# Graph message passing: node MLP, edge messages, windowed sums, residual output

A Trainium2 kernel in raw Bass, and a series of changes to it. Each change is traced through the code, then its result is given.

After a node-side MLP has filled `u_tab` and `v_tab`, the kernel works through the edges in groups of 512, four tiles of 128. For each group Pool gathers rows of `u_tab`, SP loads a 42-row window of `v_tab`, DVE builds the one-hot operands `hot_t` and `hot`, and PE forms `s_ps` alternately in banks 4 and 5. ACT copies that into `st_sb`, DVE multiplies it with the spread basis, PE and ACT take the product through `z_ps` and `t_ps` in bank 6, and PE sums the group into `seg_ps` in bank 7, which DVE adds to a window of `acc`. The stages of one group lie in successive steps on each engine, and counting semaphores such as `hot_t_ready`, `s_ready`, `st_ready`, `hot_ready`, `seg_ready` and `acc_done` order them. A second path under `Else` serves graphs whose groups do not fit a window.

## The inputs

The reference program's inputs, by name, type and shape:

~~~text
x: float32 [6250, 64]
src: int32 [200000]
dst: int32 [200000]
edge_attr_8: float32 [200000, 8]
L0_gnn_pp_W1: float32 [64, 64]
L0_gnn_pp_b1: float32 [64]
L0_gnn_pp_W2: float32 [64, 64]
L0_gnn_pp_b2: float32 [64]
L0_gnn_pi_W1: float32 [128, 64]
L0_gnn_pi_b1: float32 [64]
L0_gnn_pi_W2: float32 [64, 64]
L0_gnn_pi_b2: float32 [64]
L0_gnn_pi_W3: float32 [64, 512]
L0_gnn_ii_W1: float32 [64, 64]
L0_gnn_ii_b1: float32 [64]
L0_gnn_ii_W2: float32 [64, 64]
L0_gnn_ii_b2: float32 [64]
~~~

## The kernel

This version passes the check below. Parts that the changes do not touch are left out, as marked.

~~~python
from contextlib import ExitStack
import numpy as np
import concourse.bass as bass
from concourse import mybir
def program(nc, x, src, dst, edge_attr, pp_W1, pp_b1, pp_W2, pp_b2, pi_W1, pi_b1, pi_W2, pi_b2, pi_W3,
            ii_W1, ii_b1, ii_W2, ii_b2, out, u_tab, v_tab, loc_tab):
    f32, i32, u32, bf16 = mybir.dt.float32, mybir.dt.int32, mybir.dt.uint32, mybir.dt.bfloat16
    ALU, ACT, AX = mybir.AluOpType, mybir.ActivationFunctionType, mybir.AxisListType
    N, D = x.shape
    E, NB = edge_attr.shape
    P = 128
    EPS = 1e-5
    NPP = 50
    NP = N // NPP
    PAIRS = NPP // 2
    CHUNKS = [(q, min(4, PAIRS - q)) for q in range(0, PAIRS, 4)]
    NC = len(CHUNKS)
    HALF = 24
    X_CUTS = [0, 8, 24, 50]
    ON_ACT = (5, 6)
    SHARES = (slice(0, 112), slice(112, NP))
    TILES = 4
    GE = P * TILES
    FULL = E // GE
    PART = (E - FULL * GE) // TILES
    NG = FULL + 1
    RB = 4
    RQ = -(-NG // RB)
    W = P // 3
    BW = 512
    NBLK = -(-N // BW)
    F = NB * D
    FC = F // P
    NBT = TILES * NB
    QT = P // TILES
    UR = 8
    VR = 4
    HR = 4
    BR = 8
    BT = 4
    PIECE = 16
    PIECES = -(-FULL // PIECE)
    LD = 8
    UN = UR
    EARLY = N // 5 * 4
    EPP, LPP = EARLY // NP, (N - EARLY) // NP
    SLICE = 7
    BATCHES = -(-EPP // SLICE)
    LATE_G = NG - 33
    Y_STEP = LATE_G + 6
    LOOP_END = Y_STEP // UN * UN
    TURN = NG - 4
    assert EPP * NP == EARLY and LPP * NP == N - EARLY and LPP == 10 and Y_STEP + 4 * BATCHES < NG + 4
    assert NP * NPP == N and PART * TILES + FULL * GE == E and F == FC * P and NG <= PIECE * PIECES
    assert 3 * NB <= QT == 32 and UN % BR == 0 and 2 * D == P and RQ <= P
    ctx = ExitStack()
    with ctx:
        def sb(name, shape, dt=f32):
            return ctx.enter_context(nc.sbuf_tensor(name, shape, dt))
        def sem(name):
            return ctx.enter_context(nc.semaphore(name))
        def sems(name, n):
            return [sem(f"{name}{i}") for i in range(n)]
        x_sb = sb("x_sb", [NP, NPP * D])
        basis = sb("basis", [P, NG * NBT])
        src_e = sb("src_e", [P, NG * TILES], i32)
        loc_e = sb("loc_e", [P, NG * TILES])
        dst_e = loc_e[:, :].bitcast(i32)
        base_row = sb("base_row", [1, NG], i32)
        acc_all = sb("acc_all", [P, NBLK * BW])
        acc = acc_all[0:D + 1, :]
        ident = sb("ident", [P, P])
        ident_b = sb("ident_b", [P, P], bf16)
        iota_f = sb("iota_f", [P, BW])
        iota_i = sb("iota_i", [P, 2], i32)
        iota_p = sb("iota_p", [P, 3])
        iota_8 = sb("iota_8", [P, 1])
        spread = sb("spread", [P, NB, D], bf16)
# ... lines 79 to 113 left out
        b2row = sb("b2row", [1, D])
        uvw = sb("uvw", [P, 2, P])
        stats = sb("stats", [NP, 7, NPP])
        rowst = sb("rowst", [RQ, 5, RB])
        span1 = sb("span1", [1, 2])
        ones1 = sb("ones1", [1, P])
        zero1 = sb("zero1", [P, 1])
        dst_raw = sb("dst_raw", [RQ, RB, GE], i32)
        loc_rows = sb("loc_rows", [RQ, RB, TILES, P], bf16)
        a_t = acc_all[:, 0:PAIRS * NP]
        def v_part(c):
            start = PAIRS * NP + 12 * D * c if c < 4 else 12 * D * (c - 4)
            return acc_all[0:NP, start:start + 3 * D * CHUNKS[c][1]].bitcast(bf16).rearrange(
                "p (i w d) -> p i w d", w=3, d=D)
        h_t = st_sb[:, :, 0:4 * NP]
        u_out = basis[0:NP, 8 * PIECE * NBT:8 * PIECE * NBT + NPP * D].rearrange("p (i d) -> p i d", d=D)
        v_rest = loc_bc[0:NP].rearrange("p r e -> p (r e)").bitcast(f32).rearrange("p (r i d) -> p r i d", r=2, d=D)
        node_area = o_sb[0:NP, :, :, :].rearrange("p a c e -> p (a c e)")
        xn = node_area[:, 0:NPP * D].rearrange("p (i d) -> p i d", d=D)
        bn = node_area[:, NPP * D:NPP * (D + 6)].rearrange("p (i s) -> p i s", s=6)
        spread_ps = ctx.enter_context(nc.psum_tensor("spread_ps", [P, TILES, FC * P], f32))
        bank = [spread_ps[:, i, :] for i in range(TILES)] + [
            ctx.enter_context(nc.psum_tensor(f"bank{i}", [P, 512], f32))[:, :] for i in range(TILES, 8)]
        s_ps = [bank[4][:, 0:2 * P], bank[5][:, 0:2 * P]]
        z_ps, t_ps = bank[6][:, 0:2 * P], bank[6][:, 2 * P:2 * P + TILES * D]
        seg_ps = bank[7][0:D + 1, 0:W]
        y_area = bank[7][0:NP, D:D + SLICE * D]
        blk_ps = bank[7][0:D + 1, :]
        x_in = sems("x_in", len(X_CUTS) - 1)
        w1_in = sem("w1_in")
        w2_in = sem("w2_in")
        weights_in = sem("weights_in")
        padded = sem("padded")
        consts = sem("consts")
        rows_in = sem("rows_in")
        first = sem("first")
        var_made = sem("var_made")
        sq_done = sem("sq_done")
# ... lines 152 to 174 left out
        flag_ready = sem("flag_ready")
        base_read = sem("base_read")
        loc_ps = sem("loc_ps")
        acc_zero = sem("acc_zero")
        held = sem("held")
        ld = sems("ld", LD)
        last_in = sem("last_in")
        cols_in = sem("cols_in")
        u_in = sems("u_in", UR)
        v_in = sems("v_in", VR)
        loc_in = sems("loc_in", VR)
        part1 = sem("part1_")
        part1r = sem("part1r")
        part2 = sem("part2_")
        part3 = sem("part3_")
        loc_ready = sem("loc_ready")
        hot_t_ready = sem("hot_t_ready")
        hot_ready = sem("hot_ready")
        s_ready = sem("s_ready")
        st_ready = sem("st_ready")
        turned = sem("turned")
        spread_ready = sem("spread_ready")
        o_ready = sem("o_ready")
        z_ready = sem("z_ready")
        tt_ready = sem("tt_ready")
        t_ps_ready = sem("t_ps_ready")
        t_ready = sem("t_ready")
        seg_ready = sem("seg_ready")
        acc_done = sem("acc_done")
        g_idx = sem("g_idx")
# ... lines 205 to 223 left out
        def nodes_of(c):
            q0, n = CHUNKS[c]
            return slice(2 * q0, 2 * (q0 + n)), 2 * n
        def ld_count(k):
            return 32 * (k // LD + 1)
        N_WEIGHTS = 8
        STEPS = range(NG + 5)
        def slices_of(b):
            return range(SLICE * b, min(SLICE * b + SLICE, EPP))
        def has(g):
            return 0 <= g < NG
        def store_late(eng, b, some):
            cols = slice(b * LPP // 2 * D, (b + 1) * LPP // 2 * D)
            ol = out[EARLY:N, :].rearrange("(p i) d -> p (i d)", i=LPP)
            eng.dma_start(ol[some, cols], x_sb[some, EPP * D:][:, cols]).then_inc(stored, 16)
        @block.sync
        def _(sp):
# ... lines 241 to 250 left out
            def cut_of(k):
                return slice(k * PIECE, min((k + 1) * PIECE, FULL))
            def load_src(k):
                sp.dma_start(src_to[:, cut_of(k), :], ids(src)[:, cut_of(k), :]).then_inc(ld[k % LD], 16)
            def load_basis(k):
                sp.dma_start(bv[:, cut_of(k), :], edges[:, cut_of(k), :]).then_inc(ld[k % LD], 16)
            def load_last():
                sp.dma_start(src_e[0:PART, FULL * TILES:], rest(src)).then_inc(last_in, 16)
                sp.dma_start(basis[0:PART, FULL * NBT:], edge_attr[FULL * GE:E, :].rearrange(
                    "(p j) b -> p (j b)", j=TILES)).then_inc(last_in, 16)
# ... lines 261 to 270 left out
            sp.dma_start(dst_raw[:, 0:RB - 1, :], dst[0:whole * GE].rearrange(
                "(b q e) -> q b e", b=RB - 1, e=GE)).then_inc(rows_in, 16)
            sp.dma_start(dst_raw[0:FULL - whole, RB - 1, :], dst[whole * GE:FULL * GE].rearrange(
                "(q e) -> q e", e=GE)).then_inc(rows_in, 16)
            sp.dma_start(dst_raw[FULL - whole:FULL - whole + 1, RB - 1, 0:E - FULL * GE],
                         dst[FULL * GE:E].rearrange("(q e) -> q e", q=1)).then_inc(rows_in, 16)
            load_basis(0)
            load_src(0)
# ... lines 279 to 287 left out
            def store_v():
                for c in range(NC):
                    i, n = nodes_of(c)
                    if c == 3:
                        sp.wait_ge(loc_made, 1)
                        sp.dma_start(loc_tab.rearrange("(b q) e -> q b e", b=RB),
                                     loc_rows[:, :, :, :].rearrange("q b j p -> q b (j p)")).then_inc(loc_stored, 16)
                    sp.wait_ge(v_ready, c + 1)
                    for some in SHARES:
                        sp.dma_start(v_v[some, i, :], v_part(c)[some].rearrange("p i w d -> p i (w d)")
                                     ).then_inc(v_stored, 16)
                sp.wait_ge(v_stored, 32 * NC)
                sp.wait_ge(loc_stored, 16)
                sp.wait_ge(u_stored, 32 * NC)
            sp.wait_ge(base_read, 1)
            sp.wait_ge(flag_ready, 1)
            is_fast = sp.value_load(fast[0:1, 0:1], min_val=0, max_val=1)
            def load_x():
                sides = [(0, EPP, x[0:EARLY, :]), (EPP, NPP, x[EARLY:N, :])]
                for lo, hi, of in sides:
                    for some in SHARES:
                        sp.dma_start(x_sb[some, lo * D:hi * D], of.rearrange("(p i) d -> p (i d)", i=hi - lo)[some, :]
                                     ).then_inc(x_again, 16)
            oe = out[0:EARLY, :].rearrange("(p i) d -> p (i d)", i=EPP)
            def store_early(lo, hi):
                cols = slice(lo * D, hi * D)
                for some in SHARES:
                    sp.dma_start(oe[some, cols], x_sb[some, cols]).then_inc(stored, 16)
            def store_rest():
                sp.wait_ge(y_ready, BATCHES)
                store_early(4 * SLICE, EPP)
                for b in range(2):
                    sp.wait_ge(y_ready, BATCHES + b + 1)
                    store_late(sp, b, SHARES[0])
                sp.wait_ge(stored, 128)
            with sp.If(is_fast):
                store_v()
                for n in range(NG):
                    if has(n):
                        g = n
                        k = g // PIECE + 2
                        if g % PIECE == 0 and k < PIECES:
                            if k >= LD:
                                sp.wait_ge(part1, k - LD + 1)
                            load_src(k)
                            load_basis(k)
                        if g == (PIECES - 2) * PIECE:
                            load_last()
                        if g == PIECE // 2:
                            load_x()
                        if g == NG - 6:
                            sp.wait_ge(y_ready, 4)
                            store_early(0, 4 * SLICE)
                        start = sp.value_load(base_row[0:1, g:g + 1], min_val=0, max_val=N - W)
                        if g >= VR:
                            sp.wait_ge(hot_t_ready, g - VR + 1)
                        sp.dma_start(loc_bc[0:3 * W, g % VR, :], loc_tab[g:g + 1, :].to_broadcast(
                            [3 * W, GE])).then_inc(loc_in[g % VR], 16)
                        if g >= VR:
                            sp.wait_ge(s_ready, g - VR + 1)
                        sp.dma_start(v_win[:, g % VR, :], v_tab[bass.ds(start, W), :, :].rearrange("n w d -> w n d")
                                     ).then_inc(v_in[g % VR], 16)
                store_rest()
            with sp.Else():
                store_v()
                for k in range(PIECES):
                    if k >= LD:
                        sp.wait_ge(ld[k % LD], ld_count(k - LD))
                    if k >= 2:
                        load_src(k)
                        load_basis(k)
                    sp.dma_start(dst_to[:, cut_of(k), :], ids(dst)[:, cut_of(k), :]).then_inc(cols_in, 16)
                load_last()
                sp.dma_start(dst_e[0:PART, FULL * TILES:], rest(dst)).then_inc(cols_in, 16)
                load_x()
                sp.wait_ge(y_ready, 4)
                store_early(0, 4 * SLICE)
                store_rest()
        @block.gpsimd
        def _(pool):
            nc.gpsimd.memset(w1[:], 0.0)
            nc.gpsimd.memset(dst_raw[:, RB - 1, :], N)
            pool.drain().then_inc(padded, 1)
            nc.gpsimd.memset(ident[:], 0.0)
            pool.drain()
            nc.gpsimd.affine_select(out=ident[:], in_=ident[:], compare_op=ALU.not_equal, fill=1.0, base=0,
                                    pattern=[[-1, P]], channel_multiplier=1)
# ... lines 375 to 377 left out
            nc.gpsimd.iota(iota_i[:, 0:1], pattern=[[0, 1]], base=0, channel_multiplier=1)
            pool.drain().then_inc(consts, 1)
            nc.gpsimd.iota(iota_f[:], pattern=[[1, BW]], base=0, channel_multiplier=0,
                           allow_small_or_imprecise_dtypes=True)
            nc.gpsimd.memset(b_parts[:], 0.0)
            nc.gpsimd.memset(t_sb[:], 1.0)
            nc.gpsimd.memset(basis[:, FULL * NBT:], 0.0)
            nc.gpsimd.memset(src_e[:, FULL * TILES:], 0)
            nc.gpsimd.memset(dst_e[:, FULL * TILES:], N)
            pool.drain().then_inc(consts, 1)
            pool.wait_ge(flag_ready, 1)
            is_fast = pool.value_load(fast[0:1, 0:1], min_val=0, max_val=1)
            with pool.If(is_fast):
                pool.wait_ge(u_stored, 32 * NC)
                for g in range(NG):
                    k = g // PIECE
                    if g == FULL:
                        pool.wait_ge(last_in, 32)
                    if g % PIECE == 0:
                        pool.wait_ge(ld[k % LD], ld_count(k))
                    if g >= UR:
                        pool.wait_ge(s_ready, g - UR + 1)
                    for j in range(TILES):
                        pool.indirect_dma_start(
                            out=u_rows[:, g % UR, j, :], out_offset=None, in_=u_tab[:, :],
                            in_offset=bass.IndirectOffsetOnAxis(
                                ap=src_e[:, g * TILES + j:g * TILES + j + 1].bitcast(u32), axis=0),
                        ).then_inc(u_in[g % UR], 16)
            with pool.Else():
                pool.wait_ge(u_stored, 32 * NC)
                pool.wait_ge(v_stored, 32 * NC)
                v_lines = v_tab.rearrange("n w d -> n (w d)")
                with pool.Fori(0, NG) as g:
                    pool.wait_ge(g_idx, g + 1)
                    pool.sem_inc(held, 1)
                    for j in range(TILES):
                        pool.indirect_dma_start(
                            out=u_rows[:, 0, j, :], out_offset=None, in_=u_tab[:, :],
                            in_offset=bass.IndirectOffsetOnAxis(ap=idx_u[:, j:j + 1].bitcast(u32), axis=0),
                        ).then_inc(g_rows, 16)
                        pool.indirect_dma_start(
                            out=v_rows[:, j, :, :].rearrange("p w d -> p (w d)"), out_offset=None, in_=v_lines,
                            in_offset=bass.IndirectOffsetOnAxis(ap=idx_v[:, j:j + 1].bitcast(u32), axis=0),
                        ).then_inc(g_rows, 16)
        @block.scalar
        def _(act):
            twice = lambda v: v.rearrange("(a p c) -> a p c", a=1, c=1).to_broadcast([2, D, 1])
            for dest, source in [
                (wraw[:, 0, :], pp_W2), (wraw[:, 1:3, :], pi_W1.rearrange("(h k) d -> k h d", h=2)),
# ... lines 427 to 433 left out
            def root(h):
                i = (slice(0, HALF), slice(HALF, NPP))[h]
                act.wait_ge(var_made, h + 1)
                nc.scalar.activation(stats[:, 4, i], stats[:, 3, i], ACT.Sqrt).then_inc(sq_done, 1)
            def norm(c, h):
                act.wait_ge(scales, h + 1)
                i, n = nodes_of(c)
                for k in range(i.start, i.stop):
                    last = nc.scalar.activation(xn[:, k, :], x3[:, k, :], ACT.Identity, bias=stats[:, 6, k:k + 1],
                                                scale=stats[:, 5, k:k + 1])
                last.then_inc(normed_a, 1)
            def relu(c):
                n = CHUNKS[c][1] * NP
                act.wait_ge(ht_ps_ready, c + 1)
                if c >= 2:
                    act.wait_ge(a_ps_ready, c - 1)
                nc.scalar.activation(h_t[:, c % 2, 0:n], bank[c % 2][:, 0:n], ACT.Relu).then_inc(ht_ready, 1)
            def tanh(c):
                q0, n = CHUNKS[c]
                act.wait_ge(a_ps_ready, c + 1)
                nc.scalar.activation(a_t[:, q0 * NP:(q0 + n) * NP], bank[2 + c % 2][:, 0:n * NP], ACT.Tanh,
                                     bias=b1col[:, 0:1]).then_inc(a_ready, 1)
# ... lines 456 to 480 left out
            def v_one(c):
                n = 2 * CHUNKS[c][1]
                act.wait_ge(v_ps_ready, c + 1)
                nc.scalar.copy(v_part(c)[:, :, 0, :],
                               bank[c % 4][0:NP, 0:n * D].rearrange("p (i d) -> p i d", d=D)).then_inc(v_first, 1)
            def v_two(c):
                n = 2 * CHUNKS[c][1]
                act.wait_ge(v_rested, c + 1)
                nc.scalar.copy(v_part(c)[:, :, 1, :], v_rest[:, c % 2, 0:n, :]).then_inc(v_second, 1)
            def places(b):
                return nc.scalar.activation(loc_rows[:, b, :, :].rearrange("q a (j e) -> q a j e", j=TILES),
                                            dst_raw[:, b, :].rearrange("q (a e j) -> q a j e", a=TILES, j=TILES),
                                            ACT.Identity, bias=rowst[:, 4, b:b + 1])
            act.wait_ge(rows_done, 1)
            for c in range(NC + 1):
# ... lines 496 to 501 left out
                if c == RB - 1:
                    act.drain().then_inc(loc_made, 1)
                if c == 1:
                    act.wait_ge(wprep_pe, 4)
# ... lines 506 to 511 left out
            act.wait_ge(v_stored, 32 * NC)
            nc.scalar.copy(acc, zero1[0:D + 1, 0:1].to_broadcast([D + 1, NBLK * BW])).then_inc(acc_zero, 1)
            act.wait_ge(flag_ready, 1)
            is_fast = act.value_load(fast[0:1, 0:1], min_val=0, max_val=1)
            def tanh_z(r):
                return nc.scalar.activation(tt_sb[:, r, :], z_ps, ACT.Tanh, bias=z_bias[:, 0:1])
            def copy_t(r):
                return nc.scalar.copy(t_sb[:, r, :, 0:D].rearrange("p (h q) c -> p q h c", h=2),
                                      t_ps.rearrange("p (q h c) -> p q h c", q=2, h=2))
            def copy_st(r):
                tiles = st_sb[:, r, :].rearrange("p (a q j e) -> p j q a e", a=TILES, q=2, j=2)
                for j in range(2):
                    part = slice(j * D, (j + 1) * D)
                    for h in range(2):
                        last = nc.scalar.activation(tiles[h * D:(h + 1) * D, j], s_ps[r][part].rearrange(
                            "p (q a e) -> p q a e", q=2, a=TILES), ACT.Identity, bias=s_bias[part, 0:1])
                return last
            def make_s(n):
                act.wait_ge(s_ready, n + 1)
                if has(n - 2):
                    act.wait_ge(o_ready, n - 1)
                copy_st(n % 2).then_inc(st_ready, 1)
            def make_t(g):
                act.wait_ge(z_ready, g + 1)
                if g >= 2:
                    act.wait_ge(t_ps_ready, g - 1)
                tanh_z(g % 2).then_inc(tt_ready, 1)
                act.wait_ge(t_ps_ready, g + 1)
                if g >= 2:
                    act.wait_ge(seg_ready, g - 1)
                copy_t(g % 2).then_inc(t_ready, 1)
            def store_rest():
                for b in range(2):
                    act.wait_ge(y_ready, BATCHES + b + 1)
                    store_late(act, b, SHARES[1])
# ... lines 547 to 555 left out
            with act.Else():
                with act.Fori(0, NG) as g:
                    act.wait_ge(g_ps, g + 1)
                    copy_st(0)
                    act.drain().then_inc(g_st, 1)
                    act.wait_ge(g_z, g + 1)
                    tanh_z(0).then_inc(g_tt, 1)
# ... lines 563 to 566 left out
        def _(dve):
            x3 = x_sb[:, :].rearrange("p (i d) -> p i d", d=D)
            def bn_stats(i):
                for k in i:
                    last = nc.vector.bn_stats(bn[:, k, :], x3[:, k, :])
                return last
# ... lines 573 to 585 left out
            def scale(h):
                i = (slice(0, HALF), slice(HALF, NPP))[h]
                dve.wait_ge(sq_done, h + 1)
                nc.vector.reciprocal(stats[:, 5, i], stats[:, 4, i])
                dve.drain()
                nc.vector.scalar_tensor_tensor(out=stats[:, 6, i], in0=stats[:, 0, i], scalar=-1.0,
                                               in1=stats[:, 5, i], op0=ALU.mult, op1=ALU.mult).then_inc(scales, 1)
# ... lines 593 to 600 left out
            def u_copy(c):
                i, n = nodes_of(c)
                dve.wait_ge(u_ps_ready, c + 1)
                nc.vector.tensor_copy(u_out[:, i, :], bank[4 + c % 2][0:NP, 0:n * D].rearrange(
                    "p (i d) -> p i d", d=D)).then_inc(u_ready, 1)
# ... lines 606 to 653 left out
            nc.vector.tensor_scalar(spread[:], iota_f[:, 0:NB].unsqueeze(2).to_broadcast([P, NB, D]),
                                    iota_8[:, 0:1], None, ALU.is_equal).then_inc(made, 1)
            u_copy(4)
            u_copy(5)
# ... lines 658 to 665 left out
            dve.drain()
            nc.vector.tensor_scalar(fast[:], span1[:, 0:1], float(W), None, ALU.is_lt).then_inc(flag_ready, 1)
            nc.vector.tensor_copy(base_row[:], bank[2][0:1, 0:NG]).then_inc(base_read, 1)
            dve.wait_ge(flag_ready, 1)
            is_fast = dve.value_load(fast[0:1, 0:1], min_val=0, max_val=1)
            def v_less(c):
                n = 2 * CHUNKS[c][1]
                dve.wait_ge(v_first, c + 1)
                if c >= 2:
                    dve.wait_ge(v_ready, c - 1)
                nc.vector.tensor_tensor(v_rest[:, c % 2, 0:n, :], bank[c % 4][0:NP, 0:n * D].rearrange(
                    "p (i d) -> p i d", d=D), v_part(c)[:, :, 0, :], ALU.subtract).then_inc(v_rested, 1)
            def v_three(c):
                n = 2 * CHUNKS[c][1]
                dve.wait_ge(v_second, c + 1)
                nc.vector.tensor_tensor(v_part(c)[:, :, 2, :], v_rest[:, c % 2, 0:n, :], v_part(c)[:, :, 1, :],
                                        ALU.subtract).then_inc(v_ready, 1)
# ... lines 683 to 687 left out
            def products(r):
                return nc.vector.tensor_tensor(
                    o_sb[:, r, :, :].rearrange("p c (j e) -> p j c e", j=TILES),
                    st_sb[:, r, :].rearrange("p (j e) -> p j e", j=TILES).unsqueeze(2).to_broadcast(
                        [P, TILES, FC, P]),
                    spread_ps[:, :, :].rearrange("p j (c e) -> p j c e", c=FC), ALU.mult)
            def span_of(k):
                return min(PIECE, NG - k * PIECE)
            def parts_of(k):
                return b_parts[:, k % 2 * PIECE:k % 2 * PIECE + span_of(k), :, :]
            def rest_of(k):
                return b_rest[:, 0:span_of(k), :, :]
            def basis_of(k):
                return basis[:, k * PIECE * NBT:(k * PIECE + span_of(k)) * NBT].rearrange(
                    "p (g t b) -> p g t b", t=TILES, b=NB)
            def split_first(k):
                dve.wait_ge(ld[k % LD], ld_count(k))
                if k == PIECES - 1:
                    dve.wait_ge(last_in, 32)
                if k >= 2:
                    dve.wait_ge(turned, (k - 1) * (PIECE // BT))
                nc.vector.tensor_copy(parts_of(k)[:, :, :, 0:NB], basis_of(k)).then_inc(part1, 1)
            def split_less(k):
                dve.wait_ge(part1, k + 1)
                nc.vector.tensor_tensor(rest_of(k), basis_of(k), parts_of(k)[:, :, :, 0:NB], ALU.subtract
                                        ).then_inc(part1r, 1)
            def split_second(k):
                dve.wait_ge(part1r, k + 1)
                nc.vector.tensor_copy(parts_of(k)[:, :, :, NB:2 * NB], rest_of(k)).then_inc(part2, 1)
            def split_third(k):
                dve.wait_ge(part2, k + 1)
                nc.vector.tensor_tensor(parts_of(k)[:, :, :, 2 * NB:3 * NB], rest_of(k),
                                        parts_of(k)[:, :, :, NB:2 * NB], ALU.subtract).then_inc(part3, 1)
            def turn(m):
                g = m * BT
                dve.wait_ge(part3, g // PIECE + 1)
                if g >= BR:
                    dve.wait_ge(spread_ready, g - BR + BT)
                nc.vector.transpose(
                    bt_sb[:, g % BR:g % BR + BT, :].rearrange("p g e -> p (g e)"),
                    b_parts[:, g % (2 * PIECE):g % (2 * PIECE) + BT, :, :].rearrange("p g t q -> p (g t q)")
                ).then_inc(turned, 1)
            def places():
                dve.wait_ge(loc_ps, 1)
                for a in range(TILES):
                    last = nc.vector.tensor_copy(loc_e[:, :].rearrange("p (g a) -> p a g", a=TILES)[:, a],
                                                 bank[4 + a][:, 0:NG])
                last.then_inc(loc_ready, 1)
            def pick_t(g):
                dve.wait_ge(loc_in[g % VR], 16 * (g // VR + 1))
                if g >= 2:
                    dve.wait_ge(s_ready, g - 1)
                nc.vector.tensor_scalar(hot_t[:, g % 2, :], loc_bc[0:3 * W, g % VR, :], iota_p[0:3 * W, 0:1], None,
                                        ALU.is_equal).then_inc(hot_t_ready, 1)
            def add_early(b):
                cols = slice(slices_of(b).start * D, slices_of(b).stop * D)
                dve.wait_ge(y_ps, b + 1)
                nc.vector.tensor_tensor(x_sb[:, cols], x_sb[:, cols], y_area[:, 0:len(slices_of(b)) * D], ALU.add
                                        ).then_inc(y_ready, 1)
            def add_late():
                for b in range(2):
                    cols = slice((EPP + b * LPP // 2) * D, (EPP + (b + 1) * LPP // 2) * D)
                    dve.wait_ge(y_ps, BATCHES + b + 1)
                    nc.vector.tensor_tensor(x_sb[:, cols], x_sb[:, cols], bank[b][0:NP, 0:LPP // 2 * D], ALU.add
                                            ).then_inc(y_ready, 1)
            with dve.If(is_fast):
                split_first(0)
                split_less(0)
                split_second(0)
                split_third(0)
                turn(0)
                places()
                pick_t(0)
                for n in STEPS:
                    if n == 4:
                        dve.wait_ge(acc_zero, 1)
                    if has(n - 4):
                        g = n - 4
                        start = dve.value_load(base_row[0:1, g:g + 1], min_val=EARLY if g >= LATE_G else 0,
                                               max_val=N - W)
                        window = acc_all[0:D + 1, bass.ds(start, W)]
                        if g >= 1:
                            dve.wait_ge(acc_done, g)
                        dve.wait_ge(seg_ready, g + 1)
                        nc.vector.tensor_tensor(window, window, seg_ps, ALU.add).then_inc(acc_done, 1)
                    b = (n - Y_STEP) // 4 - 1
                    if n >= Y_STEP + 4 and n % 4 == Y_STEP % 4 and b < BATCHES:
                        dve.wait_ge(x_again, 64)
                        add_early(b)
                    k = n // PIECE + 1
                    if k < PIECES:
                        if n % PIECE == 6:
                            split_first(k)
                        if n % PIECE == 8:
                            split_less(k)
                        if n % PIECE == 10:
                            split_second(k)
                        if n % PIECE == 12:
                            split_third(k)
                    if n % BT == 2 and has(n + 2):
                        turn((n + 2) // BT)
                    if has(n + 1):
                        pick_t(n + 1)
                    if has(n - 2):
                        g = n - 2
                        if g == 0:
                            dve.wait_ge(loc_ready, 1)
                        if g >= HR:
                            dve.wait_ge(seg_ready, g - HR + 1)
                        nc.vector.tensor_tensor(
                            hot[:, g % HR, :, :],
                            loc_e[:, g * TILES:(g + 1) * TILES].unsqueeze(2).to_broadcast([P, TILES, W]),
                            iota_f[:, 0:W].unsqueeze(1).to_broadcast([P, TILES, W]),
                            ALU.is_equal).then_inc(hot_ready, 1)
                    if has(n - 1):
                        g = n - 1
                        dve.wait_ge(st_ready, g + 1)
                        if g >= 2:
                            dve.wait_ge(z_ready, g - 1)
                        dve.wait_ge(spread_ready, g + 1)
                        products(g % 2).then_inc(o_ready, 1)
                add_late()
            with dve.Else():
# ... lines 811 to 815 left out
                dve.sem_inc(g_seg, 1)
                with dve.Fori(0, NG) as g:
                    nc.vector.tensor_copy(idx_u[:], src_e[:, bass.ds(g * TILES, TILES)])
                    nc.vector.tensor_copy(dcur[:], dst_e[:, bass.ds(g * TILES, TILES)])
                    for a in range(TILES):
                        for j in range(TILES):
                            nc.vector.tensor_copy(dhot[QT * j:QT * (j + 1), a:a + 1],
                                                  dst_e[QT * a:QT * (a + 1), bass.ds(g * TILES + j, 1)])
                    values = basis[:, bass.ds(g * NBT, NBT)].rearrange("p (t b) -> p t b", b=NB)
                    parts = b_parts[:, 0, :, :]
                    left = b_rest[:, 0, :, :]
                    nc.vector.tensor_copy(parts[:, :, 0:NB], values)
                    dve.drain()
                    nc.vector.tensor_scalar(idx_v[:], dcur[:], float(N - 1), None, ALU.min).then_inc(g_idx, 1)
                    nc.vector.tensor_tensor(left, values, parts[:, :, 0:NB], ALU.subtract)
                    dve.drain()
# ... lines 832 to 846 left out
                    with dve.Fori(0, NBLK) as blk:
# ... lines 848 to 857 left out
                        dve.drain()
                dve.drain().then_inc(acc_ready, 1)
                dve.wait_ge(x_again, 64)
                for b in range(BATCHES):
# ... lines 862 to 864 left out
        def _(pe):
            TWICE = (slice(0, D), slice(D, P))
            def transposes(c):
# ... lines 868 to 870 left out
                else:
                    pe.wait_ge(normed_v, len([k for k in range(c) if k not in ON_ACT]) + 1)
                if c >= 2:
                    pe.wait_ge(ht_ready, c - 1)
# ... lines 875 to 896 left out
            def u_rows_of(c):
                pe.wait_ge(a_ready, c + 1)
                if c == 0:
                    pe.wait_ge(wprep_act, 3)
                if c >= 2:
                    pe.wait_ge(u_ready, c - 1)
                layer2(c, 0, bank[4 + c % 2]).then_inc(u_ps_ready, 1)
            def v_rows_of(c):
                if c >= 4:
                    pe.wait_ge(v_rested, c - 3)
                layer2(c, 1, bank[c % 4]).then_inc(v_ps_ready, 1)
            def warm(n):
                for _ in range(n):
                    nc.tensor.matmul(bank[7][:, 0:P], ident[:], ident[:], start=True, stop=True)
# ... lines 911 to 984 left out
            is_fast = pe.value_load(fast[0:1, 0:1], min_val=0, max_val=1)
            def has_group(n, u, lag, first, last_pass):
                if first:
                    return u >= lag
                return not last_pass or n + u - lag < NG
            def sum_v(u):
                for q in range(2):
                    for j in range(2):
                        tile = 2 * q + j
                        nc.tensor.matmul(
# ... lines 995 to 997 left out
                            start=(q == 0), stop=False)
            def place_rows(rows, r, alone):
                for q in range(2):
                    last = nc.tensor.matmul(s_ps[r][:, q * P:(q + 1) * P],
                                            rows[:, 2 * q:2 * q + 2, :].rearrange("p j k -> p (j k)"), ident[:],
                                            start=alone and q == 0, stop=(q == 1))
                return last
# ... lines 1005 to 1012 left out
            def z_group(r):
                for c in range(FC):
                    for h in range(2):
                        last = nc.tensor.matmul(z_ps[h * D:(h + 1) * D, 0:2 * P], g_sb[:, c, :],
                                                o_sb[:, r, c, 2 * h * P:(2 * h + 2) * P],
                                                start=(c == 0), stop=(c == FC - 1))
                return last
            def t_transposes(r):
                for q in range(2):
                    last = nc.tensor.transpose(t_ps[:, q * P:(q + 1) * P], tt_sb[:, r, q * P:(q + 1) * P], ident[:])
                return last
            early = acc[:, 0:EARLY].rearrange("c (p i) -> c i p", i=EPP)
            late = acc[:, EARLY:N].rearrange("c (p i) -> c i p", i=LPP)
            def y_slice(to, sums):
                for part in (slice(0, D), slice(D, NP)):
                    last = nc.tensor.matmul(to[part, :], sums[:, part], w_out[:], start=True, stop=True)
                return last
            def y_early(b, r):
                i = slices_of(b)
                for k in i[2 * r:2 * r + 2]:
                    last = y_slice(y_area[:, (k - i.start) * D:(k - i.start + 1) * D], early[:, k, :])
                    if k == i.stop - 1:
                        last.then_inc(y_ps, 1)
            def y_late():
                for b in range(2):
                    for i in range(LPP // 2):
                        last = y_slice(bank[b][0:NP, i * D:(i + 1) * D], late[:, b * LPP // 2 + i, :])
                    last.then_inc(y_ps, 1)
            def step(n, u, first, last_pass):
                def of(lag):
                    return has_group(n, u, lag, first, last_pass)
                def seen(lag, more=0):
                    return n + (u - lag + 1 + more)
                def newest():
                    pe.wait_ge(v_in[u % VR], n * (16 // VR) + 16 * (u // VR + 1))
                    pe.wait_ge(hot_t_ready, seen(0))
                    if of(2):
                        pe.wait_ge(st_ready, seen(2))
                    sum_v(u)
                    pe.wait_ge(u_in[u], n * (64 // UR) + 64)
                    place_rows(u_rows[:, u, :, :], u % 2, False).then_inc(s_ready, 1)
                turned_step = last_pass and n + u >= TURN
                if of(0) and not turned_step:
                    newest()
                if of(1):
                    if (u - 1) % BT == 0:
                        pe.wait_ge(turned, (n >> 2) + ((u - 1) // BT + 1))
                    if of(2):
                        pe.wait_ge(o_ready, seen(2))
                    spread_basis((u - 1) % BR).then_inc(spread_ready, 1)
                if of(2):
                    pe.wait_ge(o_ready, seen(2))
                    if of(3):
                        pe.wait_ge(t_ready, seen(3))
                    z_group(u % 2).then_inc(z_ready, 1)
                if of(3):
                    pe.wait_ge(t_ready, seen(3))
                    pe.wait_ge(hot_ready, seen(3))
                    if of(4):
                        pe.wait_ge(acc_done, seen(4))
                    if last_pass:
                        b, r = divmod(n + u - Y_STEP, 4)
                        if r == 0 and 1 <= b <= BATCHES:
                            pe.wait_ge(y_ready, b)
                        if 0 <= b < BATCHES:
                            y_early(b, r)
                    for j in range(TILES):
                        last = nc.tensor.matmul(seg_ps, t_sb[:, (u - 3) % 2, j, :], hot[:, (u - 3) % HR, j, :],
                                                start=(j == 0), stop=(j == TILES - 1))
                    last.then_inc(seg_ready, 1)
                if of(2):
                    pe.wait_ge(tt_ready, seen(2))
                    t_transposes(u % 2).then_inc(t_ps_ready, 1)
                if of(0) and turned_step:
                    newest()
            with pe.If(is_fast):
                pe.wait_ge(loc_ready, 1)
                for u in range(UN):
                    step(0, u, True, False)
                with pe.Fori(UN, LOOP_END, UN) as n:
                    for u in range(UN):
                        step(n, u, False, False)
                for n in range(LOOP_END, NG + 5, UN):
                    for u in range(UN):
                        step(n, u, False, True)
                pe.wait_ge(acc_done, NG)
                y_late()
            with pe.Else():
                with pe.Fori(0, NG) as g:
                    pe.wait_ge(g_s, g + 1)
                    place_rows(s_sb, 0, True).then_inc(g_ps, 1)
                    pe.wait_ge(g_turned, g + 1)
                    spread_basis(0).then_inc(g_spread, 1)
# ... lines 1106 to 1124 left out
NAMES = ["x", "src", "dst", "edge_attr_8"] + ["L0_gnn_" + n for n in (
    "pp_W1", "pp_b1", "pp_W2", "pp_b2", "pi_W1", "pi_b1", "pi_W2", "pi_b2", "pi_W3", "ii_W1", "ii_b1", "ii_W2",
    "ii_b2")]
def kernel(**inputs):
# ... lines 1129 to 1132 left out
    aps = [nc.dram_tensor(n, arrays[n].shape, mybir.dt.from_np(arrays[n].dtype), kind="ExternalInput").ap()
# ... lines 1134 to 1136 left out
    out = nc.dram_tensor("out", (n_nodes, d), f32, kind="ExternalOutput").ap()
    u_tab = nc.dram_tensor("u_tab", (n_nodes, d), f32).ap()
    v_tab = nc.dram_tensor("v_tab", (n_nodes, 3, d), mybir.dt.bfloat16).ap()
    loc_tab = nc.dram_tensor("loc_tab", (392, 512), mybir.dt.bfloat16).ap()
# ... lines 1141 to 1144 left out
~~~

## The check

Each version is built for the chip and then run in the instruction-level simulator with its race detector on. The run must end, and the outputs must be finite and agree with the reference within bounds. A version can fail by a data race (a PSUM bank conflict among them), a semaphore race, a deadlock, NaN or inf, wrong values, a read of memory that it has not written, or a refusal by the build. The simulator fills memory that was never written with NaN and refuses most reads of bytes that still belong to an earlier tile.

## Change 1, to the kernel above

~~~diff
--- before.py
+++ after.py
@@ -44,7 +44,7 @@
     UN = UR
     EARLY = N // 5 * 4
     EPP, LPP = EARLY // NP, (N - EARLY) // NP
-    SLICE = 7
+    SLICE = 6
     BATCHES = -(-EPP // SLICE)
     LATE_G = NG - 33
     Y_STEP = LATE_G + 6
@@ -137,7 +137,8 @@
         s_ps = [bank[4][:, 0:2 * P], bank[5][:, 0:2 * P]]
         z_ps, t_ps = bank[6][:, 0:2 * P], bank[6][:, 2 * P:2 * P + TILES * D]
         seg_ps = bank[7][0:D + 1, 0:W]
-        y_area = bank[7][0:NP, D:D + SLICE * D]
+        y_area = bank[7][0:NP, 2 * D:2 * D + SLICE * D]
+        iota_ps = bank[7][:, D:D + W]
         blk_ps = bank[7][0:D + 1, :]
         x_in = sems("x_in", len(X_CUTS) - 1)
         w1_in = sem("w1_in")
@@ -188,6 +189,7 @@
         part2 = sem("part2_")
         part3 = sem("part3_")
         loc_ready = sem("loc_ready")
+        iota_ready = sem("iota_ready")
         hot_t_ready = sem("hot_t_ready")
         hot_ready = sem("hot_ready")
         s_ready = sem("s_ready")
@@ -733,6 +735,10 @@
                     last = nc.vector.tensor_copy(loc_e[:, :].rearrange("p (g a) -> p a g", a=TILES)[:, a],
                                                  bank[4 + a][:, 0:NG])
                 last.then_inc(loc_ready, 1)
+            def iotas():
+                dve.wait_ge(loc_ready, 1)
+                nc.vector.tensor_copy(iota_ps, iota_f[:, 0:W])
+                dve.drain().then_inc(iota_ready, 1)
             def pick_t(g):
                 dve.wait_ge(loc_in[g % VR], 16 * (g // VR + 1))
                 if g >= 2:
@@ -757,6 +763,8 @@
                 split_third(0)
                 turn(0)
                 places()
+                iotas()
+                dve.wait_ge(iota_ready, 1)
                 pick_t(0)
                 for n in STEPS:
                     if n == 4:
@@ -769,6 +777,16 @@
                         if g >= 1:
                             dve.wait_ge(acc_done, g)
                         dve.wait_ge(seg_ready, g + 1)
+                    if has(n - 2):
+                        r = n - 2
+                        if r >= HR:
+                            dve.wait_ge(seg_ready, r - HR + 1)
+                        nc.vector.tensor_tensor(
+                            hot[:, r % HR, :, :],
+                            loc_e[:, r * TILES:(r + 1) * TILES].unsqueeze(2).to_broadcast([P, TILES, W]),
+                            iota_ps.unsqueeze(1).to_broadcast([P, TILES, W]),
+                            ALU.is_equal).then_inc(hot_ready, 1)
+                    if has(n - 4):
                         nc.vector.tensor_tensor(window, window, seg_ps, ALU.add).then_inc(acc_done, 1)
                     b = (n - Y_STEP) // 4 - 1
                     if n >= Y_STEP + 4 and n % 4 == Y_STEP % 4 and b < BATCHES:
@@ -788,17 +806,6 @@
                         turn((n + 2) // BT)
                     if has(n + 1):
                         pick_t(n + 1)
-                    if has(n - 2):
-                        g = n - 2
-                        if g == 0:
-                            dve.wait_ge(loc_ready, 1)
-                        if g >= HR:
-                            dve.wait_ge(seg_ready, g - HR + 1)
-                        nc.vector.tensor_tensor(
-                            hot[:, g % HR, :, :],
-                            loc_e[:, g * TILES:(g + 1) * TILES].unsqueeze(2).to_broadcast([P, TILES, W]),
-                            iota_f[:, 0:W].unsqueeze(1).to_broadcast([P, TILES, W]),
-                            ALU.is_equal).then_inc(hot_ready, 1)
                     if has(n - 1):
                         g = n - 1
                         dve.wait_ge(st_ready, g + 1)
@@ -1067,6 +1074,8 @@
                     z_group(u % 2).then_inc(z_ready, 1)
                 if of(3):
                     pe.wait_ge(t_ready, seen(3))
+                    if first and u == 3:
+                        pe.wait_ge(hot_ready, seen(3, 1))
                     pe.wait_ge(hot_ready, seen(3))
                     if of(4):
                         pe.wait_ge(acc_done, seen(4))
~~~

The change sets `SLICE` to 6, copies `iota_f[:, 0:W]` into `iota_ps` in bank 7, and builds `hot` from it ahead of the window add. Two things are to be checked: whether every DVE access to `iota_ps` falls when PE is writing neither `seg_ps` nor `y_area` in bank 7, and whether the moved `seg_ready` and added `hot_ready` waits can always be met.

With `SLICE = 6`, bank 7's 512 columns hold `seg_ps` at 0:42, `iota_ps` at 64:106 and `y_area` at 128:512. `iotas` writes after `loc_ready`, and DVE steps 2 and 3 read for groups 0 and 1. PE's first `seg_ps` matmul stands behind `pe.wait_ge(hot_ready, seen(3, 1))`, a wait for 3 - 3 + 1 + 1 = 2. From step 4, DVE waits for `seg_ready` n - 3, reads `iota_ps`, then issues the add that raises `acc_done` to n - 3. PE's pass n needs that count before its `y_early` and `seg_ps` matmuls, and `seg_ready` follows both in matmul order. Every access falls in a gap, and `start` clears written-bits, not the copied data.

The moved wait asks `seg_ready` for r - HR + 1 = n - 5, below the n - 3 already passed. The count of 2 needs step 3's `hot`. Ahead of it, from `pick_t(0)` on, DVE needs from PE only `s_ready` 2 and `spread_ready` 2, both raised no later than pass u = 2, and `st_ready` 2 follows `s_ready` 2 on ACT. No `seg_ps` matmul is involved, so both waits are met.

Verdict: it passes the check.

Result: the version passed the check.

## Change 2, to the kernel above

~~~diff
--- before.py
+++ after.py
@@ -139,6 +139,8 @@
         seg_ps = bank[7][0:D + 1, 0:W]
         y_area = bank[7][0:NP, D:D + SLICE * D]
         blk_ps = bank[7][0:D + 1, :]
+        iota_ps = bank[5][:, 2 * P:2 * P + W]
+        pick_ps = bank[5][0:3 * W, 2 * P + 64:2 * P + 65]
         x_in = sems("x_in", len(X_CUTS) - 1)
         w1_in = sem("w1_in")
         w2_in = sem("w2_in")
@@ -188,6 +190,7 @@
         part2 = sem("part2_")
         part3 = sem("part3_")
         loc_ready = sem("loc_ready")
+        iota_ready = sem("iota_ready")
         hot_t_ready = sem("hot_t_ready")
         hot_ready = sem("hot_ready")
         s_ready = sem("s_ready")
@@ -733,12 +736,18 @@
                     last = nc.vector.tensor_copy(loc_e[:, :].rearrange("p (g a) -> p a g", a=TILES)[:, a],
                                                  bank[4 + a][:, 0:NG])
                 last.then_inc(loc_ready, 1)
+            def iotas():
+                dve.wait_ge(loc_ready, 1)
+                nc.vector.tensor_copy(iota_ps, iota_f[:, 0:W]).then_inc(iota_ready, 1)
+                nc.vector.tensor_copy(pick_ps, iota_p[0:3 * W, 0:1]).then_inc(iota_ready, 1)
             def pick_t(g):
                 dve.wait_ge(loc_in[g % VR], 16 * (g // VR + 1))
                 if g >= 2:
                     dve.wait_ge(s_ready, g - 1)
-                nc.vector.tensor_scalar(hot_t[:, g % 2, :], loc_bc[0:3 * W, g % VR, :], iota_p[0:3 * W, 0:1], None,
-                                        ALU.is_equal).then_inc(hot_t_ready, 1)
+                if g == 0:
+                    dve.wait_ge(iota_ready, 2)
+                nc.vector.tensor_tensor(hot_t[:, g % 2, :], loc_bc[0:3 * W, g % VR, :],
+                                        pick_ps.to_broadcast([3 * W, GE]), ALU.is_equal).then_inc(hot_t_ready, 1)
             def add_early(b):
                 cols = slice(slices_of(b).start * D, slices_of(b).stop * D)
                 dve.wait_ge(y_ps, b + 1)
@@ -757,6 +766,7 @@
                 split_third(0)
                 turn(0)
                 places()
+                iotas()
                 pick_t(0)
                 for n in STEPS:
                     if n == 4:
@@ -791,13 +801,13 @@
                     if has(n - 2):
                         g = n - 2
                         if g == 0:
-                            dve.wait_ge(loc_ready, 1)
+                            dve.wait_ge(iota_ready, 2)
                         if g >= HR:
                             dve.wait_ge(seg_ready, g - HR + 1)
                         nc.vector.tensor_tensor(
                             hot[:, g % HR, :, :],
                             loc_e[:, g * TILES:(g + 1) * TILES].unsqueeze(2).to_broadcast([P, TILES, W]),
-                            iota_f[:, 0:W].unsqueeze(1).to_broadcast([P, TILES, W]),
+                            iota_ps.unsqueeze(1).to_broadcast([P, TILES, W]),
                             ALU.is_equal).then_inc(hot_ready, 1)
                     if has(n - 1):
                         g = n - 1
~~~

The change copies `iota_f[:, 0:W]` and a column of `iota_p` into bank 5 as `iota_ps` and `pick_ps`, which `hot` and `pick_t` then read. Two things are to be checked: whether those DVE reads stay apart in time from PE's writes and ACT's reads of `s_ps[1]` in bank 5, and whether `iota_ready` orders both copies before their first readers.

`s_ps[1]` is columns 0:256 of bank 5, and `pick_ps` is column 320 of the same bank on partitions 0 to 125. DVE step 1 issues `pick_t(2)`, whose wait `dve.wait_ge(s_ready, g - 1)` asks for 1: only group 0, in bank 4, is known to be complete. PE's pass u = 1 starts group 1 once `hot_t_ready` is 2, so after `pick_t(1)` of step 0, and its `place_rows` writes both halves of `s_ps[1]`. The read by `pick_t(2)` and those writes are both released, and neither waits for the other. Separate columns do not help, since a bank is one RAM per partition and PE and DVE meet in the same quadrants.

A second fault follows one step later: `hot` for group 0 reads `iota_ps` while `make_s(1)`, released by `s_ready` 2, reads `s_ps[1]` on ACT.

Each copy in `iotas` raises `iota_ready` by one, and `pick_t(0)` waits for 2 ahead of every reader, so the copies are ordered. Bank 5 is still raced.

Verdict: it fails with a data race.

Result: the version failed with a data race.

~~~text
PsumBankConflict: PSUM bank conflict (core 0): DVE READ(bank5) and the earlier PE WRITE(bank5) both use PSUM bank 5, partitions 0-31, and nothing orders them: the earlier instruction is PE instruction #162 and engine DVE is only synchronized with PE instructions through #156. Two engines may not access one 2048-byte PSUM bank within the same 32-partition quadrant at the same time, reads included and whether or not their bytes overlap (here partitions 0-127 on PE and 0-125 on DVE): the bank is one single-ported RAM per partition and the hardware does not arbitrate. On trn2 the NEFF runs to completion and NRT reports TRAINIUM_NC_ERROR_TYPE_PSUM_COLLISION (NRT_EXEC_COMPLETED_WITH_ERR, code 1004), a colliding read can return corrupted data and a colliding Activation or DVE write is mostly dropped; measured for every pairing of a PE write, an Activation read or write and a DVE read or write in one block, clean across quadrants and across banks. Order the two with a semaphore wait, or put them on different banks. (neuron-cc's scheduler fences such pairs, in a pass concourse does not run; Tile serializes the accesses to each PSUM bank.)
[cut]
~~~

## Change 3, on top of change 1

~~~diff
--- before.py
+++ after.py
@@ -137,9 +137,10 @@
         s_ps = [bank[4][:, 0:2 * P], bank[5][:, 0:2 * P]]
         z_ps, t_ps = bank[6][:, 0:2 * P], bank[6][:, 2 * P:2 * P + TILES * D]
         seg_ps = bank[7][0:D + 1, 0:W]
-        y_area = bank[7][0:NP, 2 * D:2 * D + SLICE * D]
-        iota_ps = bank[7][:, D:D + W]
+        y_area = bank[7][0:NP, D:D + SLICE * D]
         blk_ps = bank[7][0:D + 1, :]
+        iota_ps = bank[5][:, 2 * P:2 * P + W]
+        pick_ps = bank[5][0:3 * W, 2 * P + 64:2 * P + 65]
         x_in = sems("x_in", len(X_CUTS) - 1)
         w1_in = sem("w1_in")
         w2_in = sem("w2_in")
~~~

The change moves `iota_ps` from bank 7 to bank 5, returns `y_area` to column `D`, and names a `pick_ps` that no instruction uses. Two things are to be checked: whether DVE's reads of `iota_ps` for `hot` stay apart in time from PE's writes and ACT's reads of `s_ps[1]`, and whether `iota_ps` holds its values through the matmuls into bank 5.

`iota_ps` is now columns 256:298 of bank 5, beside `s_ps[1]` at 0:256. DVE step 2 opens with `hot` for group 0. By then DVE has passed `s_ready` 1 in `pick_t(2)`, and `st_ready` 1 and `spread_ready` 1 in step 1's products. PE raises `spread_ready` to 1 in pass u = 1 after `place_rows` for group 1, so that write is finished. ACT's `make_s(1)` needs only `s_ready` 2, then `copy_st` reads `s_ps[1]`. It raises `st_ready` to 2, which DVE awaits in the products later in step 2. So `hot` and `copy_st` read bank 5 with nothing between them. The Trainium skill, "PSUM — Partial Sum Buffer", counts two engines' reads on one bank and quadrant as a collision whatever the columns.

Step 3 holds a second fault, one step later: group 1's `hot` against PE's group 3 writes, released by `pick_t(3)` in step 2.

The matmuls into `s_ps[1]` address columns 0:256, and `start` clears written-bits, not data. The stored indices survive, but the collision can spoil their read.

Verdict: it fails with a data race.

Result: the version failed with a data race.

~~~text
PsumBankConflict: PSUM bank conflict (core 0): DVE READ(bank5) and the earlier Activation READ(bank5) both use PSUM bank 5, partitions 0-31, and nothing orders them: the earlier instruction is Activation instruction #65 and engine DVE is only synchronized with Activation instructions through #63. Two engines may not access one 2048-byte PSUM bank within the same 32-partition quadrant at the same time, reads included and whether or not their bytes overlap (here partitions 0-63 on Activation and 0-127 on DVE): the bank is one single-ported RAM per partition and the hardware does not arbitrate. On trn2 the NEFF runs to completion and NRT reports TRAINIUM_NC_ERROR_TYPE_PSUM_COLLISION (NRT_EXEC_COMPLETED_WITH_ERR, code 1004), a colliding read can return corrupted data and a colliding Activation or DVE write is mostly dropped; measured for every pairing of a PE write, an Activation read or write and a DVE read or write in one block, clean across quadrants and across banks. Order the two with a semaphore wait, or put them on different banks. (neuron-cc's scheduler fences such pairs, in a pass concourse does not run; Tile serializes the accesses to each PSUM bank.)
[cut]
~~~

## Change 4, on top of change 1

~~~diff
--- before.py
+++ after.py
@@ -737,8 +737,7 @@
                 last.then_inc(loc_ready, 1)
             def iotas():
                 dve.wait_ge(loc_ready, 1)
-                nc.vector.tensor_copy(iota_ps, iota_f[:, 0:W])
-                dve.drain().then_inc(iota_ready, 1)
+                nc.vector.tensor_copy(iota_ps, iota_f[:, 0:W]).then_inc(iota_ready, 1)
             def pick_t(g):
                 dve.wait_ge(loc_in[g % VR], 16 * (g // VR + 1))
                 if g >= 2:
~~~

The change removes the drain in `iotas` and attaches the `iota_ready` increment to the copy into `iota_ps` itself. Two things are to be checked: whether the DVE wait on `iota_ready` orders the completed copy before the first `hot` comparison reads `iota_ps`, and whether the `loc_ready` wait alone orders the reads in `places` before that copy overwrites part of bank 7.

`nc.vector.tensor_copy(iota_ps, iota_f[:, 0:W]).then_inc(iota_ready, 1)` now carries the increment, and the fast path still runs `dve.wait_ge(iota_ready, 1)` between `iotas()` and `pick_t(0)`. The semaphore is raised once and awaited once, at 1. The Trainium skill, "PSUM — Partial Sum Buffer", states that an increment attached to an engine instruction fires when that instruction completes. The first `hot` comparison belongs to step 2, behind that wait, so all 42 columns are in bank 7 when it reads them.

`places` issues four copies, a = 0 to 3, out of banks 4 to 7. Only a = 3 reads bank 7, columns 0:NG, which include the 64:106 that the copy overwrites. `last` is exactly this a = 3 copy, and `last.then_inc(loc_ready, 1)` fires at its end; `iotas` opens with `dve.wait_ge(loc_ready, 1)`. The overwritten columns have therefore been read. PE's first `seg_ps` matmul waits for `hot_ready` 2, raised by comparisons issued after the copy, so that side of bank 7 is ordered too.

Verdict: it passes the check.

Result: the version passed the check.

## Change 5, on top of change 1

~~~diff
--- before.py
+++ after.py
@@ -139,6 +139,7 @@
         seg_ps = bank[7][0:D + 1, 0:W]
         y_area = bank[7][0:NP, 2 * D:2 * D + SLICE * D]
         iota_ps = bank[7][:, D:D + W]
+        pick_ps = bank[7][0:3 * W, D + W:D + W + 1]
         blk_ps = bank[7][0:D + 1, :]
         x_in = sems("x_in", len(X_CUTS) - 1)
         w1_in = sem("w1_in")
@@ -737,14 +738,15 @@
                 last.then_inc(loc_ready, 1)
             def iotas():
                 dve.wait_ge(loc_ready, 1)
+                nc.vector.tensor_copy(pick_ps, iota_p[0:3 * W, 0:1])
                 nc.vector.tensor_copy(iota_ps, iota_f[:, 0:W])
                 dve.drain().then_inc(iota_ready, 1)
             def pick_t(g):
                 dve.wait_ge(loc_in[g % VR], 16 * (g // VR + 1))
                 if g >= 2:
                     dve.wait_ge(s_ready, g - 1)
-                nc.vector.tensor_scalar(hot_t[:, g % 2, :], loc_bc[0:3 * W, g % VR, :], iota_p[0:3 * W, 0:1], None,
-                                        ALU.is_equal).then_inc(hot_t_ready, 1)
+                nc.vector.tensor_tensor(hot_t[:, g % 2, :], loc_bc[0:3 * W, g % VR, :],
+                                        pick_ps.to_broadcast([3 * W, GE]), ALU.is_equal).then_inc(hot_t_ready, 1)
             def add_early(b):
                 cols = slice(slices_of(b).start * D, slices_of(b).stop * D)
                 dve.wait_ge(y_ps, b + 1)
@@ -764,7 +766,6 @@
                 turn(0)
                 places()
                 iotas()
-                dve.wait_ge(iota_ready, 1)
                 pick_t(0)
                 for n in STEPS:
                     if n == 4:
@@ -777,6 +778,8 @@
                         if g >= 1:
                             dve.wait_ge(acc_done, g)
                         dve.wait_ge(seg_ready, g + 1)
+                    if has(n + 1):
+                        pick_t(n + 1)
                     if has(n - 2):
                         r = n - 2
                         if r >= HR:
@@ -804,8 +807,6 @@
                             split_third(k)
                     if n % BT == 2 and has(n + 2):
                         turn((n + 2) // BT)
-                    if has(n + 1):
-                        pick_t(n + 1)
                     if has(n - 1):
                         g = n - 1
                         dve.wait_ge(st_ready, g + 1)
~~~

The change has `pick_t` compare with `pick_ps` in bank 7, moves it ahead of the `hot` comparison, and drops DVE's wait on `iota_ready`. Two things are to be checked: whether the drain in `iotas` alone orders both copies before `pick_t` and `hot` read them, and whether every `pick_ps` read falls when PE is not writing bank 7.

`iotas` issues the copies into `pick_ps` and `iota_ps`, then `dve.drain().then_inc(iota_ready, 1)`. The next DVE instruction to read bank 7 is `pick_t(0)`, and the first `hot` follows in step 2. An explicit drain waits until the engine is fully idle, and DVE's queue is strict FIFO, so the drain stands between both copies and every reader. The dropped wait sat on the same engine, behind the same drain, and ordered nothing more.

`pick_t(0)` to `pick_t(4)` all precede group 1's `hot` in step 3, and PE's first `seg_ps` matmul waits for `hot_ready` 2. From step 4, DVE passes `seg_ready` n - 3, runs `pick_t(n + 1)` and `hot`, then the add raising `acc_done` to n - 3. PE's pass n awaits that count before `y_early` and `seg_ps`, and its `seg_ready` covers both for DVE's next step. `pick_t(n + 1)` asks `s_ready` for n, raised in PE's pass n - 1, which needs `acc_done` n - 4 and so not the add behind it. Every read has bank 7 free of PE, with no circle.

Verdict: it passes the check.

Result: the version passed the check.

## Change 6, on top of change 4

~~~diff
--- before.py
+++ after.py
@@ -139,6 +139,7 @@
         seg_ps = bank[7][0:D + 1, 0:W]
         y_area = bank[7][0:NP, 2 * D:2 * D + SLICE * D]
         iota_ps = bank[7][:, D:D + W]
+        pick_ps = bank[7][0:3 * W, D + W:D + W + 1]
         blk_ps = bank[7][0:D + 1, :]
         x_in = sems("x_in", len(X_CUTS) - 1)
         w1_in = sem("w1_in")
@@ -738,12 +739,15 @@
             def iotas():
                 dve.wait_ge(loc_ready, 1)
                 nc.vector.tensor_copy(iota_ps, iota_f[:, 0:W]).then_inc(iota_ready, 1)
+                nc.vector.tensor_copy(pick_ps, iota_p[0:3 * W, 0:1]).then_inc(iota_ready, 1)
             def pick_t(g):
                 dve.wait_ge(loc_in[g % VR], 16 * (g // VR + 1))
                 if g >= 2:
                     dve.wait_ge(s_ready, g - 1)
-                nc.vector.tensor_scalar(hot_t[:, g % 2, :], loc_bc[0:3 * W, g % VR, :], iota_p[0:3 * W, 0:1], None,
-                                        ALU.is_equal).then_inc(hot_t_ready, 1)
+                if g == 0:
+                    dve.wait_ge(iota_ready, 2)
+                nc.vector.tensor_tensor(hot_t[:, g % 2, :], loc_bc[0:3 * W, g % VR, :],
+                                        pick_ps.to_broadcast([3 * W, GE]), ALU.is_equal).then_inc(hot_t_ready, 1)
             def add_early(b):
                 cols = slice(slices_of(b).start * D, slices_of(b).stop * D)
                 dve.wait_ge(y_ps, b + 1)
@@ -776,6 +780,8 @@
                         if g >= 1:
                             dve.wait_ge(acc_done, g)
                         dve.wait_ge(seg_ready, g + 1)
+                    if has(n + 1):
+                        pick_t(n + 1)
                     if has(n - 2):
                         r = n - 2
                         if r >= HR:
@@ -803,8 +809,6 @@
                             split_third(k)
                     if n % BT == 2 and has(n + 2):
                         turn((n + 2) // BT)
-                    if has(n + 1):
-                        pick_t(n + 1)
                     if has(n - 1):
                         g = n - 1
                         dve.wait_ge(st_ready, g + 1)
~~~

The change adds `pick_ps` in bank 7, filled by a second copy that also raises `iota_ready`, and has `pick_t` read it ahead of the `hot` comparison. Two things are to be checked: whether every `pick_t` read of `pick_ps` falls when PE is not writing bank 7, and whether the `iota_ready` waits order both copies before their first readers.

`pick_ps` is column 106 of bank 7, next to `iota_ps` at 64:106 and clear of `y_area` at 128:512. `pick_t(0)` runs before the loop and `pick_t(1)` to `pick_t(4)` in steps 0 to 3, the last ahead of group 1's `hot`; PE's first `seg_ps` matmul waits for `hot_ready` 2, so it follows them all. From step 4, `pick_t(n + 1)` sits after DVE's wait for `seg_ready` n - 3 and before the add that raises `acc_done` to n - 3. PE's pass n awaits that count before `y_early` and `seg_ps`, and matmuls complete in order, so `seg_ready` closes both before DVE's next step reads. No read meets a PE write.

Each copy in `iotas` raises `iota_ready` by one on its own completion, two in all. The wait for 1 after `iotas()` is followed by `pick_t(0)`'s `dve.wait_ge(iota_ready, 2)`, a count that only both completed copies can reach. `pick_t(0)` is the first reader of `pick_ps`, and `hot` first reads `iota_ps` in step 2, behind that wait. Both copies are ordered.

Verdict: it passes the check.

Result: the version passed the check.
